# A change to a kernel

A Trainium2 kernel in raw Bass. Each change is traced through the code before it is run; then its result is given, and at the end why.

## The inputs

From the reference program:

~~~python
kernel_name = 'mk_gps_d1_gnn_r8_c30f04'
~~~

The reference program's inputs, by name, type and shape:

~~~text
x: float32 [1250, 512]
src: int32 [20000]
dst: int32 [20000]
L0_gnn_eps: float32 []
L0_gnn_W1: float32 [512, 1024]
L0_gnn_b1: float32 [1024]
L0_gnn_g1: float32 [1024]
L0_gnn_be1: float32 [1024]
L0_gnn_W2: float32 [1024, 512]
L0_gnn_b2: float32 [512]
L0_gnn_g2: float32 [512]
L0_gnn_be2: float32 [512]
L0_mix_Wq: float32 [512, 512]
L0_mix_bq: float32 [512]
L0_mix_Wk: float32 [512, 512]
L0_mix_bk: float32 [512]
L0_mix_Wv: float32 [512, 512]
L0_mix_bv: float32 [512]
L0_mix_Wp: float32 [512, 512]
L0_mix_bp: float32 [512]
L0_ffn_hash_proj: float32 [4, 512, 64]
L0_ffn_W1: float32 [64, 512, 256]
L0_ffn_W2: float32 [64, 256, 512]
~~~

## The kernel

This version passes the check below. Parts that the changes do not touch are left out, as marked.

~~~python
import concourse.bass as bass
from concourse import mybir
from contextlib import ExitStack
import math
F32 = mybir.dt.float32
I32 = mybir.dt.int32
U32 = mybir.dt.uint32
BF16 = mybir.dt.bfloat16
F16 = mybir.dt.float16
F32R = mybir.dt.float32r
ALU = mybir.AluOpType
ACT = mybir.ActivationFunctionType
AX = mybir.AxisListType
N = 1250
NT = 10
D = 512
HID = 1024
NE = 20000
ET = 157
WIN = 28
WMAX, KSLOT = 44, 960
OHG = 4
SPREAD = 15
BATCH = [(0, 1), (1, 3), (3, 6), (6, 10)]
ROOTS = 2
NEWTON = 14
NX, NY = 6, 4
CH = [(0, 418), (418, 416), (834, 416)]
NEXP = 64
CAP = 156
FILL = 13
def rows(i):
    return min(128, N - 128 * i)
def window(t, m):
    a, b = 128 * t, min(128 * (t + m), NE)
    sigma = math.sqrt(128 * m) * N * max(a + b, 256) / (NE * NE)
    return 2 * math.ceil((N * (b * b - a * a) / (NE * NE) + 2 + 6 * sigma) / 2)
def edge_groups():
    best, pick = [0.0] * (ET + 1), [None] * ET
    for t in reversed(range(ET)):
        for m in range(1, min(4, ET - t) + 1):
            w = window(t, m)
            work = m * (33 + w) + 2 * (16 + w) + (best[t + m])
            if w <= WMAX and 5 * m * w <= KSLOT // 2 and (pick[t] is None or work < best[t]):
                best[t], pick[t] = work, (t, m, w)
    out, t = [], 0
    while t < ET:
        out.append(pick[t])
        t += pick[t][1]
    return out
GRP = edge_groups()
NG = len(GRP)
def front_schedule():
    due = []
    def at(t, *step):
        due.append((t, len(due), step))
    begin, pair, unit, turn = 12.0, 6.0, 2.7, 1.5
    spent = 0
    at(11.2, "prep", 0)
# ... lines 60 to 69 left out
    for q, (a, b) in enumerate(BATCH):
        at(8.3 + 1.7 * (b - 1) + 0.5, "sq" if q < ROOTS else "nwt", q)
        at(8.3 + 1.7 * (b - 1) + (0.9 if q < ROOTS else 5.0), "rr", q)
    for i in range(NT):
        k = begin + pair * i
        xt = k - (3.0 if i else 1.5)
        at(xt - 1.2, "xn", i)
        at(xt, "xt", i)
# ... lines 78 to 84 left out
        at(k + pair / 2 + 3.2, "xh", i)
    done = begin + pair * (NT + 0.95)
    at(done + 0.1, "ks")
    at(done + 0.2, "gts")
# ... lines 89 to 95 left out
    first = max(done + 2.2 + 12 * unit, 111.5) + 0.4
# ... lines 97 to 134 left out
LATE = 3
GROUPS = [(0, 4), (4, 8), (8, NT)]
XAT_AFTER = [[], [0], [1, 2], [3]]
ARGMAX = [(0, 3), (3, 5), (5, 7), (7, 9), (9, NT)]
def route_order():
    order = [("lgp", i) for i in range(4)]
    for i in range(NT):
        order += [("lgp", i)] if i >= 4 else []
        order += [("lgt", i), ("lgc", i)]
        order += [("am", q) for q, (_, e) in enumerate(ARGMAX) if e == i + 1]
    for i in range(NT):
        order += [("rt", i), ("xac", i)]
    return order + [("pick",)]
def bank_plan(order):
    filled, plan = [0] * 8, {}
    def fill(key, *banks):
        for b in banks:
            filled[b] += 1
        plan[key] = [(b, filled[b]) for b in banks]
# ... lines 154 to 206 left out
def expert_order():
    order = [("tr", 0), ("up", 0), ("tr", 1), ("up", 1), ("hid", 0), ("tr", 2), ("down", 0), ("hid", 1)]
    for r in range(2, 32):
        order += [("tr", r + 1)] if r + 1 < 32 else []
        order += [("up", r), ("down", r - 1), ("hid", r)]
    return order + [("down", 31)]
def eviction_order():
    order = expert_order()
    for r in range(32 - LATE, 31):
        order.remove(("down", r))
        order.insert(order.index(("hid", r + 1)) + 1, ("down", r))
    return order
def gnn_mix_moe(nc, x_in, edg_in, chk_in, wcol_in, low_in, w1g, w2g, wqkvp, hp_in, vec_in, brow_in, cst_in, we_in, out):
    xn_d = nc.dram_tensor("xn_rows", [N, D], F32, kind="Internal").ap()
    xx_d = nc.dram_tensor("xx_rows", [N, D], F32, kind="Internal").ap()
    y_d = nc.dram_tensor("y_rows", [2 * N, D], F32, kind="Internal").ap()
    with ExitStack() as ctx:
        def sb(name, shape, dt=F32):
            return ctx.enter_context(nc.sbuf_tensor(name, shape, dt))
        def sem(name):
            return ctx.enter_context(nc.semaphore("s_" + name))
        mm, transpose = nc.tensor.matmul, nc.tensor.transpose
        V, A, G = nc.vector, nc.scalar, nc.gpsimd
        SPLIT, END = 20240, 44204
        cuts = [0, 5000, 10000, SPLIT, 27896, 32896, 36992, END]
        with ExitStack() as names:
            ROUND = [names.enter_context(nc.sbuf_tensor(f"ROUND_{q}", [128, cuts[q + 1] - cuts[q]], F32R))
                     for q in range(len(cuts) - 1)]
        BIG1 = sb("BIG1", [128, SPLIT])
        BIG2 = sb("BIG2", [128, END - SPLIT])
        def big(first, size):
            return BIG1[:, first:first + size] if first < SPLIT else BIG2[:, first - SPLIT:first - SPLIT + size]
        def rounded(first, size):
            q = max(k for k in range(len(ROUND)) if cuts[k] <= first)
            return ROUND[q][:, first - cuts[q]:first - cuts[q] + size]
        def by(ap, k):
            return ap.rearrange("p (k n) -> p k n", k=k)
        XA = sb("XA", [128, NT, D])
        CST = sb("CST", [128, 743])
        VEC = sb("VEC", [128, 45])
        XG4 = sb("XG4", [128, D])
        KSUM = sb("KSUM", [128, D])
        KVB = sb("KVB", [128, 4, 128])
        KSB = sb("KSB", [128, 4, 128])
        EXTRA = sb("EXTRA", [128, 4096])
        KS32 = by(EXTRA[:, 2048:2176], 4)
        EDG = by(EXTRA[:, 2176:2176 + 2 * ET].bitcast(I32), 2)
        LOROW = sb("LOROW", [1, NG], I32)
        FLAG = sb("FLAG", [1, 4])
        FLAGI = sb("FLAGI", [1, 4], I32)
        EST = sb("EST", [128, 4])
        DC = sb("DC", [128, 2])
        IC = sb("IC", [128, 2], I32)
        ST = sb("ST", [128, NT, 6])
        MV = sb("MV", [128, NT, 2])
        RR = sb("RR", [128, NT])
        NM = sb("NM", [128, NT])
        RP1 = sb("RP1", [128, NT])
        BST = sb("BST", [128, 2, 3, 6])
        BMV = sb("BMV", [128, 2, 8])
        NEG1 = sb("NEG1", [128, 1])
        BQ1 = sb("BQ1", [128, 4])
        OPE = sb("OPE", [128, 1])
        EPS = sb("EPS", [128, 1])
        TRIB = sb("TRIB", [128, 128], BF16)
        ONEB = sb("ONEB", [128, 128], BF16)
        TIDX = sb("TIDX", [128, 32], I32)
        SCIDX = sb("SCIDX", [128, 32], I32)
        PS = ctx.enter_context(nc.psum_tensor("PS", [128, 8, 512], F32))
        IDN = CST[:, 0:128]
        TRI = CST[:, 128:256]
        IOTA = CST[:, 256:544]
        BD = CST[:, 544:672]
        VAL = CST[:, 672:682]
        AID = CST[:, 682:702]
        ONE = CST[:, 742:743]
# ... lines 283 to 286 left out
        XT, HTL, HTH = by(big(XT0, 5000), 4), by(rounded(XT0, 5000), 4), by(rounded(XT0 + 5000, 5000), 4)
        HTHf = HTH.bitcast(F32)
        XN, XNL, XNH = by(big(XN0, 5120), NT), by(rounded(XN0, 5120), NT), by(rounded(XN0 + 5120, 5120), NT)
        XNHf, XNLf = XNH.bitcast(F32), XNL.bitcast(F32)
        AT16 = by(big(AT0, 6250).bitcast(F16), NT)
        ATR = [rounded(AT0 + 6400 + 418 * s, 418) for s in range(3)]
        QT = by(big(QT0, 5000), 4)
        QZL, QZH = by(rounded(QT0, 5000), 4), by(rounded(RW0, 5000), 4)
        QZHf = QZH.bitcast(F32)
        GTS = by(big(KK0, 2048), 4)
        TMP = by(big(TM0, 2048), 4)
        WV = by(big(TM0, 2048), 4)
        WK, WQ = by(big(RW0, 2048), 4), by(big(RW0 + 2048, 2048), 4)
        PHI = [TMP[:, 0, :], TMP[:, 2, :], big(KK0, 512), big(KK0 + 512, 512)]
        BK, BP = big(BR0, 512), KSB[:, :, :].rearrange("p r e -> p (r e)")
        KEYOH = by(big(XT0 + 5000, OHG * KSLOT // 2).bitcast(F16), OHG)
        SRCOH = big(XT0 + 7240, OHG * 256).bitcast(F16).rearrange("p (g m w) -> p g m w", g=OHG, m=4)
        KEYF, SMF, NSM = (big(XT0 + 8264 + ET * q, ET) for q in range(3))
        IOTA16 = big(XT0 + 5000 + OHG * KSLOT // 2, NT * WMAX // 2).bitcast(F16)
        DIF = by(big(XT0 + 8884, 512).bitcast(F16), 8)
        WP = by(big(OH0, 2048), 4)
        CHK, WCOL = by(big(QT0 + 4100, 2 * ET).bitcast(I32), 2), big(QT0 + 4100 + 3 * ET, ET)
        NWV = by(big(QT0 + 4900, 16), 4)
        SELB = big(XT0 + 9868, 128)
        KBI, REL, ORD = (big(XT0 + 9396 + ET * q, ET) for q in range(3))
        FRWi = big(QT0 + 4100 + 2 * ET, ET)[0:1, :].bitcast(I32)
        ZR = [XG4[:, 0:418], KVB[:, :, :].rearrange("p r e -> p (r e)")[:, 0:418], XG4[:, 0:418]]
        ML, MH = by(rounded(AT0, 2048), 4), by(rounded(AT0 + 2048, 2048), 4)
        MHf = MH.bitcast(F32)
        W1, W1L, W1H = by(big(XN0, 4096), 8), by(rounded(XN0, 4096), 8), by(rounded(XN0 + 4096, 4096), 8)
        W1Hf = W1H.bitcast(F32)
        W2AT = [KK0 + 2048 * t for t in range(4)]
        W2, W2L, W2H = ([by(f(a + d, 1024), 8) for a in W2AT] for f, d in ((big, 1024), (rounded, 1024), (rounded, 0)))
        H1AT = [QT0 + N * t for t in range(4)] + [AT0 + N * t for t in range(4)]
        H1, H1L = [big(a, N) for a in H1AT], [rounded(a, N) for a in H1AT]
        H1HAT = [AT0 + 4 * N, AT0 + 5 * N, BR0, BR0 + N, SPLIT - N, 10124, 10124 + N, 10124 + 2 * N]
        H1H = [rounded(a, N) for a in H1HAT]
        H1Hf = [a.bitcast(F32) for a in H1H]
        H2 = by(big(XT0, 5000), 4)
        HPX = by(big(XT0 + 5000, 1028), 4)
        HP = HPX[:, :, 0:256]
        ZERO = KVB[:, :, :].rearrange("p r e -> p (r e)")
        XNF = XN
        GXW = big(TM0, 512)
        OHW = big(TM0 + 512, 256)
        IOTAW = IOTA[:, 0:250]
        TM2 = by(big(41088, 2048), 4)
        RB = big(43136, 1024)
        RT = big(XT0, 4608)
        LG = big(41232, 2560).rearrange("p (a e) -> p a e", a=4 * NT)
        WIN1, WIN2 = (big(43792 + 160 * q, 160).rearrange("p (i a b) -> p i a b", i=NT, a=4) for q in range(2))
        IOTB, REV = big(44112, 32).bitcast(BF16), big(44144, 32).bitcast(BF16)
        AHL = big(44176, 20).bitcast(BF16)
        AHI, ALO = AHL[:, 0:20], AHL[:, 20:40]
        S1 = big(18316, 1924)
        off = [0]
        def scr(n):
            off[0] += n
            return S1[:, off[0] - n:off[0]]
        IOTAQ = scr(64).bitcast(F16)
        BEFORE = scr(16).rearrange("p (a b) -> p a b", a=4)
        SAME = scr(20)
        MX, IR, RANK = scr(40), scr(40), scr(40)
        PICK = scr(80).rearrange("p (i k h) -> p i k h", i=NT, k=2)
        REST = scr(20)
        SEL = scr(10).bitcast(BF16)
        SELI, ODDI = scr(20).bitcast(I32), scr(20).bitcast(I32)
        ODD, SIGN, BASE, PAIR = scr(20), scr(20), scr(20), scr(20)
        RAW, POSf, QS = scr(20), scr(20), scr(20)
        NM2, RSTD, VHX, SQX = scr(NT), scr(32), scr(32), scr(32)
        BSX = scr(12).rearrange("p (j a) -> p j a", j=2)
        MVX = scr(4).rearrange("p (j a) -> p j a", j=2)
        SHX, NWT = scr(2).bitcast(I32), scr(2)
        FIRST = scr(1)
        QP = scr(10).bitcast(F16)
        OHS = scr(320).bitcast(BF16).rearrange("p (i e) -> p i e", i=NT)
        EQB = scr(768).bitcast(BF16).rearrange("p (a e) -> p a e", e=NEXP)
        OHE = RT[:, 0:640].bitcast(BF16).rearrange("p (i k e) -> p i k e", i=NT, k=2)
        PRD = RT[:, 640:1920].rearrange("p (i k e) -> p i k e", i=NT, k=2)
        LQ = RT[:, 1920:3200].bitcast(BF16).rearrange("p (a q) -> p a q", a=20)
        RP, RPH, RPL = (RT[:, 3200 + 320 * q:3520 + 320 * q].bitcast(BF16).rearrange("p (a r) -> p a r", a=20)
                        for q in range(3))
        VIDX = RT[:, 4200:4264].rearrange("p (a r) -> p a r", a=2)
        XG = [TM2[:, 0, :], TM2[:, 1, :], TM2[:, 2, :], XG4[:, :], big(4608, D), big(5120, D)]
        HG = S1[:, 900:1412].rearrange("p (s d) -> p s d", s=2)
        SQUARE = S1[:, 1412:1924]
        HT = TM2[:, 3, :].rearrange("p (s d) -> p s d", s=2)
        XTT = [a[:, :, :].rearrange("p r e -> p (r e)") for a in (KSB, KVB)]
        YS = [RB[:, 0:512], RB[:, 512:1024], KSUM[:, :], big(4096, D)]
        YL = big(20240, 10240).rearrange("p (i a d) -> p i a d", i=NT, a=2)
        HOT = by(rounded(KK0, 1250 * LATE), LATE)
        YHI, YLO = (by(rounded(36992 + 512 * LATE * q, 512 * LATE), LATE) for q in range(2))
        LTK, LTQ = big(36992 + 1024 * LATE, LATE), by(big(36992 + 1025 * LATE, 5 * LATE), LATE)
        yv = y_d.rearrange("(t a) d -> t a d", a=2)
        ring = [big(q, 2048) for q in [6028, 8076, 14220, 16268, *W2AT, *range(20240, 30481, 2048), 10124, 12172]]
        ring += [XA[:, 4 * q:4 * q + 4, :].rearrange("p i d -> p (i d)") for q in range(2)]
        ring += [big(0, 2048), big(2048, 2048)]
        ring += [EXTRA[:, 2048 * q:2048 * q + 2048] for q in range(2)]
        NR = len(ring)
        NPR = (NR + 1) // 2
        SPLIT_W = range(NR, NR + 6)
        def loads(e):
            return 2 if e in SPLIT_W else 1
        def landed(r):
            return 16 * sum(loads(e) for q in range(r % NPR, r + 1, NPR) for e in (2 * q, 2 * q + 1))
        order = front_schedule()
        plan = bank_plan(order)
        ro = expert_order()
        def at_of(key):
            return plan[key][0]
        full = [sem(f"full{b}") for b in range(8)]
        moved = [sem(f"moved{b}") for b in range(8)]
        sd_row = [sem(f"d_row{i}") for i in range(NT)]
        sd_edg, sd_cst, sd_vec, sd_brow, sd_w1, sd_hp, sd_yz, sd_out = (
            sem("d_" + n) for n in ("edg", "cst", "vec", "brow", "w1", "hp", "yz", "out"))
        sd_w2 = [sem(f"d_w2{q}") for q in range(2)]
        sd_w = {n: sem("d_w" + n) for n in "kvqp"}
        sd_we = [sem(f"d_we{q}") for q in range(NPR)]
        sd_half, sd_xal = sem("d_half"), sem("d_xal")
        sd_xx = [sem(f"d_xx{g}") for g in range(len(GROUPS))]
        sd_xg = [sem(f"d_xg{q}") for q in range(NX)]
        sd_ys = [sem(f"d_ys{q}") for q in range(NY)]
        (s_pool, s_key, s_dif, s_oh, s_soa, s_sod, s_koh, s_st, s_sq, s_rr, s_xn, s_xh, s_xl, s_res0, s_ke,
         s_phi, s_ksum, s_g, s_ope, s_qe, s_q, s_atr, s_agg, s_hth, s_htl, s_qz, s_qzl,
         s_kvt, s_mh) = (
            sem(n) for n in ("pool", "key", "dif", "oh", "soa", "sod", "koh", "st", "sq", "rr", "xn", "xh", "xl", "res0",
                             "ke", "phi", "ksum", "g", "ope", "qe", "q", "atr",
                             "agg", "hth", "htl", "qz", "qzl", "kvt", "mh"))
        s_hot, s_xz, s_nwt = sem("hot"), sem("xz"), sem("nwt")
        (s_link, s_w1h, s_w1s, s_w2s, s_nv, s_ns, s_nb, s_relu, s_h1h, s_h1s, s_xst, s_rstd, s_nm, s_sel, s_par, s_lgz, s_ohs, s_lq,
         s_tidx, s_res, s_most) = (
            sem(n) for n in ("link", "w1h", "w1s", "w2s", "nv", "ns", "nb", "relu", "h1h", "h1s", "xst", "rstd", "nm", "sel",
                             "par", "lgz", "ohs", "lq", "tidx", "res", "most"))
        fu = {n: sem("fu_" + n) for n in
              ("load", "idx", "w", "row", "xt", "xc", "up", "gelu", "down", "yc", "sc", "xg", "ys", "hid", "dve", "tab", "end", "nrm", "fin", "drop", "dy")}
        ra = {n: sem("ra_" + n) for n in ("one", "sum", "end", "x", "t", "u", "s")}
        ra.update({n: fu[n] for n in ("idx", "row", "dve")})
        M2 = CAP - 64
        EX = big(20240, 2048)
# ... lines 426 to 431 left out
        XRAW = big(26660, D)[0:M2, :]
        DROP, DIDX = big(27172, 20), big(27192, 20).bitcast(I32)
        IT, IS = big(26640, 1)[0:M2, :].bitcast(I32), big(26641, 1)[0:M2, :].bitcast(I32)
        DSTC, SRCC = EDG[:, 1, :], EDG[:, 0, :]
        NKEY = {"key": 1, "bad": 2, "flag": 3}
        TILES = [0] + [t + m for t, m, _ in GRP]
        SRC_ON_ACT = [g % 3 != 0 for g in range(NG)]
        def stored(sems, last, n):
            return [(sems[q % n], 16 * (q // n + 1)) for q in range(max(0, last - n + 1), last + 1)]
        LAST = [(31 - LATE - q) // NY + 1 for q in range(NY)]
        def conv_free(j):
            if j % NT == NT - 1:
                b, use = plan["agg", j // NT][3]
                return full[b], use
            return s_agg, (j // NT) * (NT - 1) + j % NT + 1
        def end_of_experts(eng):
            b, use = at_of(("down", 31))
            eng.wait_ge(full[b], use)
            for sm, value in stored(sd_ys, 31 - LATE, NY):
                eng.wait_ge(sm, value)
        def tensor(pe):
            def products(o, ah, al, bh, bl, first, last):
                mm(o, ah, bh, start=first, stop=False)
                mm(o, ah, bl, start=False, stop=False)
                return mm(o, al, bh, start=False, stop=last)
            def bank(key):
                b, use = at_of(key)
                if use > 1:
                    pe.wait_ge(moved[b], use - 1)
                return b, use
# ... lines 462 to 618 left out
            def rows_of_x(f):
                pe.wait_ge(s_res0, NT)
                for g, (a, e) in enumerate(GROUPS):
                    b, use = bank(("xat", f, g))
                    for i in range(a, e):
                        ins = transpose(PS[:, b, 128 * (i - a):128 * (i - a) + rows(i)], XA[0:rows(i), i, 128 * f:128 * f + 128],
                                        IDN[0:rows(i), 0:rows(i)])
                    ins.then_inc(full[b], 1)
# ... lines 627 to 656 left out
            for step in route_order():
                kind = step[0]
                if kind in ("lgp", "lgt"):
# ... lines 660 to 664 left out
                    b, use = at_of(("lg", i))
                    for t in range(3) if kind == "lgp" else (3,):
                        bx, ux = at_of(("xat", t, g))
                        pe.wait_ge(moved[bx], ux)
# ... lines 669 to 678 left out
            def idle(b, n):
                for q in range(n):
                    mm(PS[:, b, 0:257], HPX[:, 0, 0:128], HPX[:, 1, :], start=True, stop=True)
# ... lines 682 to 711 left out
            for step in ro:
# ... lines 713 to 715 left out
                if kind == "tr":
                    pe.wait_ge(sd_xg[r % NX], 16 * (r // NX + 1))
                    for k in range(4):
                        ins = transpose(PS[:, b, 128 * k:128 * k + 128], XG[r % NX][:, 128 * k:128 * k + 128], IDN)
                elif kind == "up":
                    bt, ut = at_of(("tr", r))
                    pe.wait_ge(moved[bt], ut)
                    if r == 31:
                        pe.wait_ge(sd_half, 32)
                    else:
                        pe.wait_ge(sd_we[r % NPR], landed(r))
                    for k in range(4):
                        for j in range(2):
                            buf = ring[(2 * r + j) % NR]
                            ins = mm(PS[64 * j:64 * j + 64, b, 0:256], XTT[s][:, 128 * k + 64 * j:128 * k + 64 * j + 64],
                                     buf[:, 256 * k:256 * k + 256], start=(k == 0), stop=(k == 3))
                elif kind == "hid":
                    bu, uu = at_of(("up", r))
                    pe.wait_ge(moved[bu], uu)
                    for f2 in range(2):
                        ins = transpose(PS[:, b, 128 * f2:128 * f2 + 128], HG[:, s, 128 * f2:128 * f2 + 128], IDN)
                else:
                    bh, uh = at_of(("hid", r))
                    pe.wait_ge(moved[bh], uh)
                    if r == 31:
                        pe.wait_ge(sd_we[r % NPR], landed(r))
                    for f2 in range(2):
                        for j in range(2):
                            buf = ring[(2 * r + j) % NR]
                            ins = mm(PS[64 * j:64 * j + 64, b, :], HT[:, s, 128 * f2 + 64 * j:128 * f2 + 64 * j + 64],
                                     buf[:, 1024 + 512 * f2:1024 + 512 * f2 + 512], start=(f2 == 0), stop=(f2 == 1))
                ins.then_inc(full[b], 1)
            pe.wait_ge(s_res, 1)
            most = pe.value_load(FLAGI[0:1, 1:2], min_val=0, max_val=2 * N)
            with pe.If(most >= 64):
                end_of_experts(pe)
                full_pe(pe)
            for i in range(NT + 1):
                for j, ts in ((i, range(LATE - 1)), (i - 1, range(LATE - 1, LATE))):
                    if 0 <= j < NT:
                        n, (b, use) = rows(j), at_of(("fin", j))
                        for t in ts:
                            if t == 0 and j < 8:
                                pe.wait_ge(moved[b], use - 1)
                            elif t == 0:
                                pe.wait_ge(s_res, 1 + j - 8 + 1)
                            if j == 0:
                                pe.wait_ge(s_hot, t + 1)
                                bd, ud = at_of(("down", 32 - LATE + t))
                                pe.wait_ge(moved[bd], ud)
                            mm(PS[0:n, b, :], HOT[:, t, 128 * j:128 * j + n], YHI[:, t, :], start=(t == 0), stop=False)
                            ins = mm(PS[0:n, b, :], HOT[:, t, 128 * j:128 * j + n], YLO[:, t, :], start=False,
                                     stop=(t == LATE - 1))
                        if j < i:
                            ins.then_inc(full[b], 1)
        def vector(dve):
            done = [0]
            def link(ins):
                done[0] += 1
                ins.then_inc(s_link, 1)
                dve.wait_ge(s_link, done[0])
# ... lines 777 to 781 left out
            for step in order:
                kind = step[0]
                if kind == "prep" and step[1] == 0:
                    dve.wait_ge(sd_edg, 48)
                    V.tensor_scalar(KBIi, SRCC, 7, None, ALU.arith_shift_right)
# ... lines 787 to 964 left out
            def residual(i):
                n, (b, use) = rows(i), at_of(("p", i))
                dve.wait_ge(moved[b], use)
                V.scalar_tensor_tensor(XA[0:n, i, :], XA[0:n, i, :], NM[0:n, i:i + 1], BP[0:n, :], ALU.add,
                                       ALU.add).then_inc(s_res0, 1)
            def norm(t, s, m, key, buf, gam, bet):
                for c, (o, w) in enumerate(CH):
                    b, use = at_of((*key, c))
# ... lines 973 to 1000 left out
            def add_x(f):
                for g, (a, e) in enumerate(GROUPS):
                    o, w = 128 * a, min(128 * e, N) - 128 * a
                    b, use = at_of(("xat", f, g))
                    dve.wait_ge(full[b], use)
                    dve.wait_ge(s_relu, 9 + f if f < 3 else 12 + g)
                    V.tensor_tensor(H2[:, f, o:o + w], H2[:, f, o:o + w], PS[:, b, 0:w], ALU.add).then_inc(moved[b], 1)
            V.tensor_copy(TRIB[:, :], TRI).then_inc(s_ohs, 1)
# ... lines 1009 to 1121 left out
            for step in eviction_order():
# ... lines 1123 to 1131 left out
                elif kind == "down":
                    dve.wait_ge(full[b], use)
                    t = r - (32 - LATE)
                    if r >= NY:
                        dve.wait_ge(sd_ys[r % NY], 16 * min(r // NY, LAST[r % NY]))
                    if t >= 0:
                        link(V.tensor_tensor(YS[r % NY], PS[:, b, :], XG[r % NX], ALU.add))
# ... lines 1139 to 1141 left out
                    else:
                        V.tensor_tensor(YS[r % NY], PS[:, b, :], XG[r % NX], ALU.add).then_inc(moved[b], 1)
                    if r == 31 - 2 * LATE:
                        link(V.tensor_copy(LTK, TIDX[:, 32 - LATE:32]))
                        link(V.scalar_tensor_tensor(LTQ, IOTA[:, 0:5].unsqueeze(1).broadcast_to([128, LATE, 5]), -250.0,
                                                    LTK.unsqueeze(2).broadcast_to([128, LATE, 5]), ALU.mult, ALU.add))
                    if 32 - 2 * LATE <= r < 32 - LATE:
                        t = r - (32 - 2 * LATE)
                        V.tensor_tensor(HOT[:, t, :].rearrange("p (q w) -> p q w", q=5),
                                        IOTA[:, 0:250].unsqueeze(1).broadcast_to([128, 5, 250]),
                                        LTQ[:, t, :].unsqueeze(2).broadcast_to([128, 5, 250]), ALU.is_equal).then_inc(s_hot, 1)
            dve.wait_ge(s_res, 1)
            most = dve.value_load(FLAGI[0:1, 1:2], min_val=0, max_val=2 * N)
# ... lines 1155 to 1159 left out
            for i in range(NT + 1):
# ... lines 1161 to 1166 left out
                if i > 0:
                    n, (b, use) = rows(i - 1), at_of(("fin", i - 1))
                    y = YL[0:n, i - 1, 0, :]
                    dve.wait_ge(full[b], use)
                    dve.wait_ge(s_link, done[0] - (1 if i < NT else 0))
                    V.scalar_tensor_tensor(y, y, 0.5, PS[0:n, b, :], ALU.mult, ALU.add).then_inc(s_res, 1)
        def scalar(act):
# ... lines 1174 to 1181 left out
            for step in order:
# ... lines 1183 to 1271 left out
                elif kind == "w1h":
# ... lines 1273 to 1275 left out
                    A.copy(W1H[:, t, :], W1[:, t, :]).then_inc(s_w1h, 1)
            def norm(t, m, buf):
                act.wait_ge(s_nv, t + 1)
                A.activation(m[:, 3:4], m[:, 2:3], ACT.Sqrt).then_inc(s_ns, 1)
                act.wait_ge(s_nb, t + 1)
                for a, e in GROUPS if t == 11 else [(0, NT)]:
                    part = buf[:, 128 * a:min(128 * e, N)]
                    A.activation(part, part, ACT.Relu, bias=m[:, 7:8], scale=m[:, 5:6]).then_inc(s_relu, 1)
            for t in range(8):
                for c, (o, w) in enumerate(CH):
# ... lines 1286 to 1302 left out
            for step in route_order():
# ... lines 1304 to 1311 left out
                elif kind == "xac":
                    i, n, (b, use) = step[1], rows(step[1]), at_of(("rt", step[1]))
                    act.wait_ge(full[b], use)
                    act.wait_ge(s_nm, NT)
                    A.activation(XA[0:n, i, :], PS[0:n, b, :], ACT.Identity, bias=NM[0:n, i:i + 1]).then_inc(moved[b], 1)
                    act.wait_ge(moved[b], use)
                    act.dma_start(xx_d[128 * i:128 * i + n, :], XA[0:n, i, :]).then_inc(sd_xx[i // 4], 16)
            A.activation(FIRST, EPS[:, 0:1], ACT.Gelu)
            def squares(r):
                act.wait_ge(sd_xg[r % NX], 16 * (r // NX + 1))
                if r:
                    act.wait_ge(s_xst, r)
                A.activation(SQUARE, XG[r % NX], ACT.Square, accum_out=SQX[:, r:r + 1]).then_inc(s_xst, 1)
            for step in [ro[0], ro[2], ro[1], *ro[3:]]:
                kind, r, (b, use) = step[0], step[1], at_of(step)
# ... lines 1327 to 1354 left out
            for g, (i, e) in enumerate(GROUPS):
                act.wait_ge(sd_xx[g], 16 * (e - i))
            act.wait_ge(sd_yz, 16 * 20)
            act.wait_ge(sd_out, 16 * NT)
        def gpsimd(pool):
# ... lines 1360 to 1381 left out
                    def newton(ins):
                        nonlocal done
                        done += 1
                        ins.then_inc(s_nwt, 1)
                        pool.wait_ge(s_nwt, done)
# ... lines 1387 to 1401 left out
            G.memset(ZERO, 0.0).then_inc(s_pool, 1)
            G.memset(XG4[:, 128:512], 0.0)
            G.memset(XG4[:, 0:128], 1.0 / D).then_inc(s_pool, 1)
            b, use = at_of(("h1", 7, 2))
            pool.wait_ge(full[b], use)
            G.memset(HPX[:, :, 256:257], -1.0 / D).then_inc(s_pool, 1)
            def gather_pair(r):
                G.indirect_dma_start(out=XG[r % NX], out_offset=None, in_=xx_d[:, :],
                                     in_offset=bass.IndirectOffsetOnAxis(ap=TIDX[:, r:r + 1], axis=0),
                                     bounds_check=N - 1, oob_is_err=False).then_inc(sd_xg[r % NX], 16)
            def scatter_pair(r):
                b, use = at_of(("down", r))
                pool.wait_ge(moved[b], use)
                G.indirect_dma_start(out=y_d[:, :], out_offset=bass.IndirectOffsetOnAxis(ap=SCIDX[:, r:r + 1], axis=0),
                                     in_=YS[r % NY], in_offset=None, bounds_check=2 * N - 1,
                                     oob_is_err=False).then_inc(sd_ys[r % NY], 16)
            step = [0]
            def chain(ins):
                step[0] += 1
                ins.then_inc(s_par, 1)
                pool.wait_ge(s_par, step[0])
# ... lines 1423 to 1431 left out
            for g, (i, e) in enumerate(GROUPS):
                pool.wait_ge(sd_xx[g], 16 * (e - i))
            b, use = at_of("slots")
            pool.wait_ge(full[b], use)
            for r in range(NX):
                gather_pair(r)
            b, use = at_of("slots")
            pool.wait_ge(moved[b], use)
            pool.wait_ge(sd_yz, 16 * 20)
            for r in range(32):
                if r + NX < 32:
                    b, use = at_of(("down", r))
                    pool.wait_ge(moved[b], use)
                    late = r + NX - (32 - LATE)
                    if late >= 0:
                        G.memset(XG[r % NX], 0.0).then_inc(s_xz, 1)
                        pool.wait_ge(s_xz, late + 1)
                    gather_pair(r + NX)
                if r != 1 and r - 1 <= 31 - LATE:
                    scatter_pair(max(r - 1, 0))
            pool.wait_ge(s_res, 1)
            most = pool.value_load(FLAGI[0:1, 1:2], min_val=0, max_val=2 * N)
            with pool.If(most >= 64):
                end_of_experts(pool)
                full_pool(pool)
        def sync(sp):
            def load_expert(e):
                sp.dma_start(ring[e % NR], we_in[e]).then_inc(sd_we[e // 2 % NPR], 16)
            def load_half(e, h):
                sem = sd_half if e >= 62 and h == 0 else sd_we[e // 2 % NPR]
                sp.dma_start(ring[e % NR][:, 1024 * h:1024 * h + 1024], we_in[e][:, 1024 * h:1024 * h + 1024]).then_inc(sem, 16)
            sp.dma_start(EDG[:, :, :], edg_in.rearrange("p (a t) -> p a t", a=2)).then_inc(sd_edg, 16)
            sp.dma_start(WCOL, wcol_in[:, :]).then_inc(sd_edg, 16)
            sp.dma_start(CHK[:, 0:2, :], chk_in.rearrange("p (a t) -> p a t", a=2)).then_inc(sd_edg, 16)
            for i in range(NT):
                n = rows(i)
                sp.dma_start(XA[0:n, i, :], x_in[128 * i:128 * i + n, :]).then_inc(sd_row[i], 16)
                if i == 2:
                    sp.dma_start(LOROW[:, :], low_in[:, 0:NG]).then_inc(sd_edg, 16)
                    sp.dma_start(FRWi, low_in[:, NG:NG + ET]).then_inc(sd_edg, 16)
            sp.wait_ge(s_q, 12)
            sp.dma_start(WV, wqkvp[1].rearrange("(k p) n -> p k n", p=128)).then_inc(sd_w["v"], 16)
            sp.wait_ge(s_key, NKEY["flag"])
            for b, use in plan["agg", 2]:
                sp.wait_ge(full[b], use)
            far = sp.value_load(FLAGI[0:1, 0:1], min_val=0, max_val=2000)
            with sp.If(far >= WIN):
                wide_sp(sp)
            sp.dma_start(big(XN0, 4096), w1g[:, :]).then_inc(sd_w1, 16)
            b, use = at_of(("kvt",))
            sp.wait_ge(full[b], use)
            for t in range(4):
                if t == 2:
                    for e in range(NR - 2, NR):
                        load_expert(e)
                    b, use = at_of(("p", NT - 1))
                    sp.wait_ge(full[b], use)
                sp.dma_start(W2[t], w2g.rearrange("(k p) (t n) -> t p k n", p=128, t=4)[t]).then_inc(sd_w2[t // 2], 16)
            sp.wait_ge(s_pool, 5)
            for i in range(20):
                n = min(128, 2 * N - 128 * i)
                sp.dma_start(y_d[128 * i:128 * i + n, :], ZERO[0:n, :]).then_inc(sd_yz, 16)
            b, use = at_of(("h1", 7, 2))
            sp.wait_ge(full[b], use)
            sp.dma_start(HP, hp_in.rearrange("(k p) n -> p k n", p=128)).then_inc(sd_hp, 16)
            for e in range(4):
                load_expert(e)
            for t in range(4):
                b, use = at_of(("h2", t, 2))
                sp.wait_ge(full[b], use)
                load_expert(4 + t)
            for e in range(8, NR - 6):
                load_expert(e)
            for q in range(2):
                sp.wait_ge(sd_xx[q], 64)
                load_expert(NR - 6 + q)
            sp.wait_ge(sd_xg[0], 16)
            for e in range(NR - 4, NR - 2):
                load_expert(e)
            for e in range(NR, 62, 2):
                pair = (e - NR) // 2
                if e in SPLIT_W:
                    b, use = at_of(("up", pair))
                    sp.wait_ge(full[b], use)
                    load_half(e, 0)
                    load_half(e + 1, 0)
                b, use = at_of(("down", pair))
                sp.wait_ge(full[b], use)
                if e in SPLIT_W:
                    load_half(e, 1)
                    load_half(e + 1, 1)
                else:
                    load_expert(e)
                    load_expert(e + 1)
            b, use = at_of(("down", (62 - NR) // 2))
            sp.wait_ge(full[b], use)
            for h in range(2):
                for e in range(62, 64):
                    load_half(e, h)
            sp.wait_ge(s_res, 1)
            most = sp.value_load(FLAGI[0:1, 1:2], min_val=0, max_val=2 * N)
            with sp.If(most >= 64):
                end_of_experts(sp)
                full_sp(sp)
            for sm, value in stored(sd_ys, 31 - LATE, NY):
                sp.wait_ge(sm, value)
            for i in range(NT):
                n = rows(i)
                sp.dma_start(YL[0:n, i, :, :], yv[128 * i:128 * i + n, :, :]).then_inc(sd_row[i], 16)
        def wide_dve(eng):
            n = [0]
            def link(ins):
                n[0] += 1
                ins.then_inc(ra["dve"], 1)
                eng.wait_ge(ra["dve"], n[0])
# ... lines 1547 to 1573 left out
        def wide_sp(eng):
            for i in range(NT):
                m = rows(i)
                eng.wait_ge(ra["x"], i + 1)
                eng.dma_start(xn_d[128 * i:128 * i + m, :], XNF[0:m, i, :]).then_inc(ra["s"], 16)
            eng.wait_ge(ra["s"], 16 * NT)
            eng.wait_ge(ra["end"], 1)
        def wide_pool(eng):
            eng.wait_ge(ra["s"], 16 * NT)
            with eng.Fori(0, ET):
                eng.wait_ge(ra["idx"], 1)
                eng.sem_clear(ra["idx"])
                G.indirect_dma_start(out=GXW, out_offset=None, in_=xn_d[:, :],
                                     in_offset=bass.IndirectOffsetOnAxis(ap=IC[:, 0:1], axis=0)).then_inc(fu["xg"], 16)
                eng.drain().then_inc(ra["row"], 1)
# ... lines 1589 to 1610 left out
        def take(eng, name, value):
            eng.wait_ge(fu[name], value)
            eng.sem_clear(fu[name])
        def full_dve(eng):
            n = [0]
            def link(ins):
                n[0] += 1
                ins.then_inc(fu["dve"], 1)
                eng.wait_ge(fu["dve"], n[0])
# ... lines 1620 to 1637 left out
            with eng.Fori(0, NEXP) as e:
# ... lines 1639 to 1645 left out
                n[0] = 0
                link(V.bn_stats(BSX[0:M2, 0, :], XG[0][0:M2, :]))
                link(V.bn_aggr(MVX[0:M2, 0, :], BSX[0:M2, 0, :]))
                v, y, sh, t = VHX[0:M2, 0:1], RSTD[0:M2, 0:1], SHX[0:M2, 0:1], NWT[0:M2, 0:1]
# ... lines 1650 to 1652 left out
                for q in range(3):
                    link(V.tensor_tensor(t, y, y, ALU.mult))
                    link(V.tensor_tensor(t, t, v, ALU.mult))
                    link(V.scalar_tensor_tensor(y, t, 1.5, y, ALU.subtract, ALU.mult))
                link(V.tensor_copy(XRAW, XG[0][0:M2, :]))
                eng.sem_clear(fu["dve"])
                V.tensor_scalar(XG[0][0:M2, :], XG[0][0:M2, :], y, None, ALU.mult).then_inc(fu["nrm"], 1)
                take(eng, "xt", 1)
                V.tensor_copy(XTT[0][:, :].rearrange("p (k n) -> p k n", k=4)[:, :, 0:M2],
                              PS[:, 0, :].rearrange("p (k n) -> p k n", k=4)[:, :, 0:M2]).then_inc(fu["xc"], 1)
                take(eng, "down", 1)
                V.tensor_tensor(YS[0][0:M2, :], PS[0:M2, 4, :], XRAW, ALU.add).then_inc(fu["yc"], 1)
                take(eng, "sc", 1)
            V.memset(DC[:, 0:1], 0.0).then_inc(fu["fin"], 1)
            V.memset(DC[:, 1:2], 0.0).then_inc(fu["end"], 1)
        def full_pool(eng):
            eng.wait_ge(fu["drop"], 1)
            eng.wait_ge(sd_xal, 32)
            for q in range(20):
                n = rows(q // 2)
                if q >= 8:
                    eng.wait_ge(fu["dy"], 16 * (q - 7))
                G.indirect_dma_start(out=y_d[:, :], out_offset=bass.IndirectOffsetOnAxis(ap=DIDX[0:n, q:q + 1], axis=0),
                                     in_=XA[0:n, q // 2, :], in_offset=None, bounds_check=2 * N - 1,
                                     oob_is_err=False).then_inc(fu["dy"], 16)
            with eng.Fori(0, NEXP):
                take(eng, "idx", 1)
                G.indirect_dma_start(out=XG[0][0:M2, :], out_offset=None, in_=xx_d[:, :],
                                     in_offset=bass.IndirectOffsetOnAxis(ap=IT, axis=0)).then_inc(fu["xg"], 16)
                eng.drain().then_inc(fu["row"], 1)
                take(eng, "yc", 1)
                G.indirect_dma_start(out=y_d[:, :], out_offset=bass.IndirectOffsetOnAxis(ap=IS, axis=0),
                                     in_=YS[0][0:M2, :], in_offset=None, bounds_check=2 * N - 1,
                                     oob_is_err=False).then_inc(fu["ys"], 16)
                eng.drain().then_inc(fu["sc"], 1)
        def full_sp(eng):
            for q in range(2):
                eng.dma_start(XA[:, 4 * q:4 * q + 4, :],
                              xx_d[512 * q:512 * q + 512, :].rearrange("(i p) d -> p i d", p=128)).then_inc(sd_xal, 16)
            with eng.Fori(0, NEXP) as e:
                take(eng, "load", 1)
                eng.dma_start(EX[:, :], we_in[bass.ds(e, 1), :, :].rearrange("a p n -> (a p) n")).then_inc(fu["w"], 16)
            take(eng, "end", 1)
            eng.wait_ge(fu["dy"], 16 * 20)
        def full_act(eng):
            with eng.Fori(0, NEXP):
                take(eng, "gelu", 1)
                A.activation(HT[:, 0, 0:2 * M2], PS[:, 2, 0:2 * M2], ACT.Gelu).then_inc(fu["hid"], 1)
        def full_pe(eng):
            take(eng, "tab", 1)
            for j in range(20):
                last = mm(PS[0:M2, 0, 0:NEXP], L2[:, j, :], R2F[:, j, :], start=(j == 0), stop=(j == 19))
            last.then_inc(fu["up"], 1)
            with eng.Fori(0, NEXP):
                take(eng, "nrm", 1)
                for k in range(4):
                    last = nc.tensor.transpose(PS[:, 0, 128 * k:128 * k + M2], XG[0][0:M2, 128 * k:128 * k + 128],
                                               IDN[0:M2, 0:M2])
                last.then_inc(fu["xt"], 1)
                take(eng, "xc", 1)
                take(eng, "w", 16)
                for f2 in range(2):
                    for k in range(4):
                        last = mm(PS[:, 2, M2 * f2:M2 * f2 + M2], EX[:, 256 * k + 128 * f2:256 * k + 128 * f2 + 128],
                                  XTT[0][:, 128 * k:128 * k + M2], start=(k == 0), stop=(k == 3))
                last.then_inc(fu["gelu"], 1)
                take(eng, "hid", 1)
                for f2 in range(2):
                    last = mm(PS[0:M2, 4, :], HT[:, 0, M2 * f2:M2 * f2 + M2],
                              EX[:, 1024 + 512 * f2:1024 + 512 * f2 + 512], start=(f2 == 0), stop=(f2 == 1))
                last.then_inc(fu["down"], 1)
            eng.wait_ge(fu["fin"], 1)
        block = ctx.enter_context(nc.Block())
# ... lines 1726 to 1730 left out
def constants(np):
# ... lines 1732 to 1739 left out
    for i in range(NT):
        c[:, 672 + i] = 64 - 1000 * ((128 * i + p) >= N)
        for k in range(2):
# ... lines 1743 to 1745 left out
            c[:, 722 + 2 * i + k] = v % 16
    return c
def kernel(**inputs):
    import numpy as np
# ... lines 1750 to 1753 left out
    def tiles(a):
        return a.reshape(ET, 128).T
# ... lines 1756 to 1767 left out
    def cols(a):
        return a.reshape(-1, 128).T
# ... lines 1770 to 1787 left out
    for name, a in arrays.items():
        a = np.ascontiguousarray(a)
        ins[f"in_{name}"] = a
        args.append(nc.dram_tensor(f"in_{name}", a.shape, _mybir.dt.from_np(a.dtype), kind="ExternalInput").ap())
    out = nc.dram_tensor("out_0", (N, D), _mybir.dt.float32, kind="ExternalOutput").ap()
# ... lines 1793 to 1796 left out
~~~

## The check

Each version is built for the chip and then run in the instruction-level simulator with its race detector on. The run must end, and the outputs must be finite and agree with the reference within bounds. A version can fail by a data race, a semaphore race, a deadlock, NaN or inf, wrong values, a read of memory that it has not written, or a refusal by the build. The simulator fills memory that was never written with NaN and refuses most reads of bytes that still belong to an earlier tile. The race detector takes semaphore waits and drains, with what follows from them, as order. Queue order serves between TensorE's matmuls and transposes, except in the row-tile case below; on another engine it does not order a compute instruction's write after an earlier compute instruction's read, whatever the distance. It also counts as data races, when nothing orders them, two engines on one PSUM bank and 32-partition quadrant, reads included; two matmuls from different row tiles of one tiling mode into one bank and quadrant; and two Pool instructions in which different Q7 cores both read or both write the same 16 partitions, the cores being counted from each operand's start partition. A wait on an engine's compute instruction covers its earlier compute instructions. Most reads of SBUF or PSUM bytes last written under another tensor's name are refused, padding included.

## Change 1, to the kernel above

~~~diff
--- before.py
+++ after.py
@@ -24,7 +24,7 @@
 BATCH = [(0, 1), (1, 3), (3, 6), (6, 10)]
 ROOTS = 2
 NEWTON = 14
-NX, NY = 6, 4
+NX, NY = 5, 4
 CH = [(0, 418), (418, 416), (834, 416)]
 NEXP = 64
 CAP = 156
@@ -367,7 +367,7 @@
         RP, RPH, RPL = (RT[:, 3200 + 320 * q:3520 + 320 * q].bitcast(BF16).rearrange("p (a r) -> p a r", a=20)
                         for q in range(3))
         VIDX = RT[:, 4200:4264].rearrange("p (a r) -> p a r", a=2)
-        XG = [TM2[:, 0, :], TM2[:, 1, :], TM2[:, 2, :], XG4[:, :], big(4608, D), big(5120, D)]
+        XG = [TM2[:, 0, :], TM2[:, 1, :], TM2[:, 2, :], XG4[:, :], big(4608, D)]
         HG = S1[:, 900:1412].rearrange("p (s d) -> p s d", s=2)
         SQUARE = S1[:, 1412:1924]
         HT = TM2[:, 3, :].rearrange("p (s d) -> p s d", s=2)
@@ -376,17 +376,24 @@
         YL = big(20240, 10240).rearrange("p (i a d) -> p i a d", i=NT, a=2)
         HOT = by(rounded(KK0, 1250 * LATE), LATE)
         YHI, YLO = (by(rounded(36992 + 512 * LATE * q, 512 * LATE), LATE) for q in range(2))
-        LTK, LTQ = big(36992 + 1024 * LATE, LATE), by(big(36992 + 1025 * LATE, 5 * LATE), LATE)
+        LTK, LTQ = big(32800, LATE), by(big(32800 + LATE, 5 * LATE), LATE)
         yv = y_d.rearrange("(t a) d -> t a d", a=2)
-        ring = [big(q, 2048) for q in [6028, 8076, 14220, 16268, *W2AT, *range(20240, 30481, 2048), 10124, 12172]]
+        ring = [big(q, 2048) for q in [6028, 8076, 14220, 16268, *W2AT[0:3], 28432, *range(20240, 28431, 2048), W2AT[3], 30480,
+                                       10124, 12172]]
         ring += [XA[:, 4 * q:4 * q + 4, :].rearrange("p i d -> p (i d)") for q in range(2)]
         ring += [big(0, 2048), big(2048, 2048)]
         ring += [EXTRA[:, 2048 * q:2048 * q + 2048] for q in range(2)]
-        NR = len(ring)
+        PARTED = [(big(5120, 768), 0), (big(32528, 256), 768), (XA[:, 8:10, :].rearrange("p i d -> p (i d)"), 1024)]
+        NR = len(ring) + 1
         NPR = (NR + 1) // 2
         SPLIT_W = range(NR, NR + 6)
+        def weights(e, first, size):
+            if e % NR < NR - 1:
+                return ring[e % NR][:, first:first + size]
+            part, begin = [p for p in PARTED if p[1] <= first][-1]
+            return part[:, first - begin:first - begin + size]
         def loads(e):
-            return 2 if e in SPLIT_W else 1
+            return 2 if e in SPLIT_W else len(PARTED) if e % NR == NR - 1 else 1
         def landed(r):
             return 16 * sum(loads(e) for q in range(r % NPR, r + 1, NPR) for e in (2 * q, 2 * q + 1))
         order = front_schedule()
@@ -726,9 +733,8 @@
                         pe.wait_ge(sd_we[r % NPR], landed(r))
                     for k in range(4):
                         for j in range(2):
-                            buf = ring[(2 * r + j) % NR]
                             ins = mm(PS[64 * j:64 * j + 64, b, 0:256], XTT[s][:, 128 * k + 64 * j:128 * k + 64 * j + 64],
-                                     buf[:, 256 * k:256 * k + 256], start=(k == 0), stop=(k == 3))
+                                     weights(2 * r + j, 256 * k, 256), start=(k == 0), stop=(k == 3))
                 elif kind == "hid":
                     bu, uu = at_of(("up", r))
                     pe.wait_ge(moved[bu], uu)
@@ -741,9 +747,8 @@
                         pe.wait_ge(sd_we[r % NPR], landed(r))
                     for f2 in range(2):
                         for j in range(2):
-                            buf = ring[(2 * r + j) % NR]
                             ins = mm(PS[64 * j:64 * j + 64, b, :], HT[:, s, 128 * f2 + 64 * j:128 * f2 + 64 * j + 64],
-                                     buf[:, 1024 + 512 * f2:1024 + 512 * f2 + 512], start=(f2 == 0), stop=(f2 == 1))
+                                     weights(2 * r + j, 1024 + 512 * f2, 512), start=(f2 == 0), stop=(f2 == 1))
                 ins.then_inc(full[b], 1)
             pe.wait_ge(s_res, 1)
             most = pe.value_load(FLAGI[0:1, 1:2], min_val=0, max_val=2 * N)
@@ -1456,10 +1461,14 @@
                 full_pool(pool)
         def sync(sp):
             def load_expert(e):
-                sp.dma_start(ring[e % NR], we_in[e]).then_inc(sd_we[e // 2 % NPR], 16)
+                if e % NR < NR - 1:
+                    sp.dma_start(ring[e % NR], we_in[e]).then_inc(sd_we[e // 2 % NPR], 16)
+                else:
+                    for part, begin in PARTED:
+                        sp.dma_start(part, we_in[e][:, begin:begin + part.shape[1]]).then_inc(sd_we[e // 2 % NPR], 16)
             def load_half(e, h):
-                sem = sd_half if e >= 62 and h == 0 else sd_we[e // 2 % NPR]
-                sp.dma_start(ring[e % NR][:, 1024 * h:1024 * h + 1024], we_in[e][:, 1024 * h:1024 * h + 1024]).then_inc(sem, 16)
+                landing = sd_half if e >= 62 and h == 0 else sd_we[e // 2 % NPR]
+                sp.dma_start(weights(e, 1024 * h, 1024), we_in[e][:, 1024 * h:1024 * h + 1024]).then_inc(landing, 16)
             sp.dma_start(EDG[:, :, :], edg_in.rearrange("p (a t) -> p a t", a=2)).then_inc(sd_edg, 16)
             sp.dma_start(WCOL, wcol_in[:, :]).then_inc(sd_edg, 16)
             sp.dma_start(CHK[:, 0:2, :], chk_in.rearrange("p (a t) -> p a t", a=2)).then_inc(sd_edg, 16)
@@ -1482,7 +1491,7 @@
             sp.wait_ge(full[b], use)
             for t in range(4):
                 if t == 2:
-                    for e in range(NR - 2, NR):
+                    for e in (20, 21):
                         load_expert(e)
                     b, use = at_of(("p", NT - 1))
                     sp.wait_ge(full[b], use)
@@ -1500,15 +1509,17 @@
                 b, use = at_of(("h2", t, 2))
                 sp.wait_ge(full[b], use)
                 load_expert(4 + t)
-            for e in range(8, NR - 6):
+            for e in range(8, 16):
                 load_expert(e)
             for q in range(2):
                 sp.wait_ge(sd_xx[q], 64)
-                load_expert(NR - 6 + q)
+                load_expert(16 + q)
             sp.wait_ge(sd_xg[0], 16)
-            for e in range(NR - 4, NR - 2):
+            for e in (18, 19, 22):
+                if e == 22:
+                    sp.wait_ge(sd_xx[2], 32)
                 load_expert(e)
-            for e in range(NR, 62, 2):
+            for e in range(NR, 61, 2):
                 pair = (e - NR) // 2
                 if e in SPLIT_W:
                     b, use = at_of(("up", pair))
@@ -1523,9 +1534,14 @@
                 else:
                     load_expert(e)
                     load_expert(e + 1)
-            b, use = at_of(("down", (62 - NR) // 2))
+            b, use = at_of(("down", (61 - NR) // 2))
             sp.wait_ge(full[b], use)
-            for h in range(2):
+            load_expert(61)
+            load_half(62, 0)
+            b, use = at_of(("down", (63 - NR) // 2))
+            sp.wait_ge(full[b], use)
+            load_half(63, 0)
+            for h in range(1, 2):
                 for e in range(62, 64):
                     load_half(e, h)
             sp.wait_ge(s_res, 1)
@@ -1667,7 +1683,7 @@
             V.memset(DC[:, 1:2], 0.0).then_inc(fu["end"], 1)
         def full_pool(eng):
             eng.wait_ge(fu["drop"], 1)
-            eng.wait_ge(sd_xal, 32)
+            eng.wait_ge(sd_xal, 64)
             for q in range(20):
                 n = rows(q // 2)
                 if q >= 8:
@@ -1689,6 +1705,8 @@
             for q in range(2):
                 eng.dma_start(XA[:, 4 * q:4 * q + 4, :],
                               xx_d[512 * q:512 * q + 512, :].rearrange("(i p) d -> p i d", p=128)).then_inc(sd_xal, 16)
+            for i in (8, 9):
+                eng.dma_start(XA[0:rows(i), i, :], xx_d[128 * i:128 * i + rows(i), :]).then_inc(sd_xal, 16)
             with eng.Fori(0, NEXP) as e:
                 take(eng, "load", 1)
                 eng.dma_start(EX[:, :], we_in[bass.ds(e, 1), :, :].rearrange("a p n -> (a p) n")).then_inc(fu["w"], 16)
~~~

### Trace

1. The diff, in order:
- NX goes from 6 to 5, and XG loses `big(5120, D)`; this touches sd_xg and every `XG[r % NX]`.
- LTK and LTQ move from 40064 to 32800..32818.
- Ring slot 7 becomes 28432, slots 8 to 11 are 20240..28432, slot 12 is `W2AT[3]`, slot 13 is 30480.
- A 23rd slot, PARTED, has three pieces: 5120..5888, 32528..32784 and XA tiles 8 and 9. NR becomes 23 and NPR 12.
- `weights`, `loads`, the PE operands, `load_expert` and `load_half` follow.
- The sync loads are renumbered, with a wait on sd_xx[2] before expert 22 and a new tail for 61, 62 and 63.
- The full path reloads XA tiles 8 and 9; sd_xal 32 becomes 64.

2. Count of the ring. 4 + 3 + 1 + 4 (20240, 22288, 24336, 26384) + 2 + 2 = 16, then 2 + 2 + 2, giving 22, so NR = 23 and `NPR = (NR + 1) // 2` = 12. sd_we gains one semaphore and sd_xg loses one; the total stays. KK0 is defined in omitted lines. The sizes and `cuts` place it at 32896 (HOT's 3750 must fit inside one ROUND piece, W2AT's four slots end at 41088 where TM2 starts), QT0 at 27896, AT0 at 20240 and XT0 at 0. These are inferred.

3. Does PARTED address correctly? `weights(e, 256*k, 256)` gives 0, 256, 512 in the 768-wide piece and 768 in the 256-wide piece. The down operands at 1024 and 1536 fall in the XA piece at 0 and 512. `load_half(e, 0)` would ask for 1024 columns of a 768 piece, but halves are used for 23..28 (slots 0..5) and 62, 63 (slots 16, 17) only. Experts 22 and 45 go through `load_expert`, three DMAs each, and `loads` returns 3 for both.

4. Reuse of slots. Loop `range(NR, 61, 2)`: e = 23 waits on pair 0 and refills slots 0, 1, last read by experts 0, 1. e = 45 waits for down 11; slot 22 held expert 22 and slot 0 held expert 23, both of pair 11. e = 59 waits for down 18; slots 13 and 14 held 36 and 37, pair 18. Then 61 and half of 62 wait for down 19: experts 38 and 39. Half of 63 waits for down 20: expert 40. Each refill follows the last reader. In the split steps half 0 waits only for `up`, and the upper half waits for `down`; the two halves are read by those kinds respectively.

5. Landing counts. Pair 0 waits for 32. Pair 11: experts 22 (three) and 23 (two halves), 80. Pair 22 on semaphore 10: (2 + 1 + 3) * 16 = 96. Pair 31 on semaphore 7: 2 + 2 + 2 gives 96, because its first halves go to sd_half, awaited at 32. Could pair r + 12 increment before pair r's wait is met? Its first expert 2r + 24 is loaded in step e = 2r + 23, which waits for up r or down r, and up r itself waited on `landed(r)`. So no wait short of its full count can be fed by a later pair. For pair 31, upper halves are issued after down 20, past pair 19's wait at 64. This respects the Trainium skill's warning on the DMA page that only the full count shows all data landed.

6. First fill. Slots 20, 21 are still EXTRA, loaded at t == 2. Slot 7 at 28432 is loaded after full of ("h2", 3, 2); it lies over H1, whose readers in the h2 matmuls are done by then, as slots 8 onward relied on too. Slot 12 over W2[3] comes after the same wait. Slots 16, 17 wait for sd_xx 64, slots 18, 19 for sd_xg[0].

7. Expert 22's pieces. Is HPX (5000..6028) still read when 5120..5888 is written? The logits matmuls and `idle` read it; calls of `idle` are in omitted lines. The load is behind `sp.wait_ge(sd_xg[0], 16)`, and that gather came after Pool's `wait_ge(full[b], use)` for "slots". PE work up to slots is therefore ordered. `idle` reads 5000..5128 and 5257..5514, which the former XG[4] and XG[5] gathers overwrote under that same slots wait, so it adds no later reader. The piece stops at 5888, short of slot 0 at 6028.

8. XA tiles 8 and 9: ACT writes them in "xac" and stores them to xx_d with `sd_xx[i // 4]`, i = 8, 9 giving 32. `sp.wait_ge(sd_xx[2], 32)` stands before the load of 22, so the writes and the store's reads have finished. The piece 32528..32784 covers the tail of H1[3] (31646..32896), dead after h2, and starts where slot 13 ends.

9. LTK at 32800..32818 clears the piece's end 32784 and KK0 at 32896. It is written under BIG2 at down 25, read by LTQ through `link`, and LTQ is read by HOT at 26..28. Nothing printed writes there between. Its old place at 40064 would now sit in slot 12, still holding expert 58.

10. Late buffers over ring slots. HOT (32896..36646) covers slots 4 and 5, last experts 50 and 51, pair 25; HOT is first written after full of down 26. YHI and YLO span 36992..40064: slot 6 ends with expert 52, pair 26. Slot 12 ends with 58, pair 29; only YLO at t = 1 (39040) and t = 2 reach it, at downs 30 and 31, after down 29 on PE. At t = 0 YLO ends exactly at 39040. The write lines are omitted but index by t.

11. YL (20240..30480) covers slots 7 to 11, experts 53..57, pairs 26..28. The reload waits for scatters through 28, and scatter 28 waits for moved of down 28. Slot 13 with expert 59 starts at 30480, outside.

12. Gathers with five buffers. Gather r + 5 waits for moved of down r. PE's tr(r + 1) comes before down(r - 1), and it needs only moved of down(r - 4); no cycle. The last three use XG[4], XG[0], XG[1], memset after downs 24, 25, 26; the delayed evictions 29 and 30 hold distinct buffers. ACT's `squares(r)` feeds the norm used before down r; those lines are omitted, and the dependence does not involve NX. XG[4]'s bytes have BIG1 content from H2 and HPX, so unfilled rows are finite.

13. Full path. Two block loads plus rows 128 and 98 give 64 on sd_xal, which Pool awaits; SP issues them after `end_of_experts(sp)`. Pool reads only `XA[0:n]`, so stale weight rows 98..127 of tile 9 stay unread. full_dve is partly omitted.

14. Weighing: no fault was found. The riskiest access is the DMA of expert 22 over HPX and XA tiles 8, 9, closed by `sp.wait_ge(sd_xg[0], 16)` and `sp.wait_ge(sd_xx[2], 32)`; next is YLO over slot 12, closed by the wait on full of down 30. What remains is an omitted user of 5632..5888 or 32528..32818. The version is expected to pass.

Verdict before the run: it passes the check (chance of passing: 85 in 100).

### Result

The version passed the check.

## Why change 1 passed

A near version failed with a data race:

~~~text
RaceCondition: Single-core race (core 0)
WRITE(BIG2) without proper synchronization with prior op WRITE(BIG2) that updates s_d_we5 to 80, but this WRITE only waited on s_d_we5 >= 64. The prior op is SDMA packets on HWDGE queue of SP (qSPDynamicHW) engines 0,1,2,3,4,5,6,7,8,9,10,11,12,13,14,15 (#110 on engine 0).
Prior Instruction I-236 :  SP DMACopy out=[dt.float32@BIG2_set+18800:[[23964, 128], [1, 2048]]] in=[dt.float32@in_we_set+15204352:[[2048, 128], [1, 2048]]] queue=qSPDynamicHW mode=Copy oob_is_err=True cce_op=AluOpType.bypass single_packet=False ant_dge_precooked=True  update:S[s_d_we5]+=16
[cut]
~~~

From that version to this one:

~~~diff
--- before.py
+++ after.py
@@ -377,5 +377,5 @@
         HOT = by(rounded(KK0, 1250 * LATE), LATE)
         YHI, YLO = (by(rounded(36992 + 512 * LATE * q, 512 * LATE), LATE) for q in range(2))
-        LTK, LTQ = big(36992 + 1024 * LATE, LATE), by(big(36992 + 1025 * LATE, 5 * LATE), LATE)
+        LTK, LTQ = big(32800, LATE), by(big(32800 + LATE, 5 * LATE), LATE)
         yv = y_d.rearrange("(t a) d -> t a d", a=2)
         ring = [big(q, 2048) for q in [6028, 8076, 14220, 16268, *W2AT[0:3], 28432, *range(20240, 28431, 2048), W2AT[3], 30480,
~~~

The change moves `W2AT[3]` to ring slot 12. By the message, `BIG2_set+18800` is 20240 + 18800 = 39040, so the slot spans 39040..41088. It holds experts 12, 35 and 58. The old LTK/LTQ place, `36992 + 1024 * LATE` = 40064 (18 columns, to 40082), lies inside it.

The near version's message shows this. Source offset 15204352 / 262144 = 58, and s_d_we5 is 58 // 2 % 12 = 5. Expert 58 lifts it to 80, while the second write had only waited for 64, which is `landed(17)`. The message does not print that second write. The two versions differ only in the LTK/LTQ line, so it is the `V.tensor_copy(LTK, ...)` at down 25 or the LTQ write after it. Expert 58 is issued in the e = 57 step, after down 17, and only up 29 waits for its landing. A write at down 25 is therefore unordered with it and could also spoil weights (not run on a chip).

The passing version puts `LTK, LTQ = big(32800, LATE), ...` at 32800..32818, between the PARTED piece ending at 32784 and HOT at 32896.

In the kernel before the change, `W2AT[3]` was slot 7 of 22. Its last expert was 51, pair 25, so the wait on full of down 25 protected the write. The rule is the message's: a write by a DMA on SP's queue and a VectorE write to the same bytes need an ordering wait.

The trace in hindsight. The forecast was right. Step 9 decided it: "Its old place at 40064 would now sit in slot 12, still holding expert 58" is the near version's fault, matched by the message's offset and expert number. Step 14 ranks expert 22's DMA as riskiest and YLO over slot 12 next, though the near run broke on step 9's place. Step 2's inferred KK0 = 32896 is confirmed by the message: 39040 - 6144. Steps 7, 10, 12 and 13 rested partly on left-out lines (`idle` calls, YHI/YLO writes, the norm, full_dve). The pass settles the doubt about an omitted user of 5632..5888 or 32528..32818 on the paths the run took. Whether the run took the full path is not printed.

To carry over. When ring slots are renumbered or the ring lengthened, recompute for each scratch buffer written late over a slot, once experts have been loaded there, which expert that slot last holds, and check that the scratch write waits for that expert's load and last read.
